# Two-layer graph transformer with edge features, then gated expert MLPs

A Trainium2 kernel in raw Bass, and a series of changes to it. Each change is traced through the code, then its result is given.

The kernel projects node blocks into key/value, query and skip tables, runs attention over 392 tiles of 128 edges, merges the partial sums across tiles and finishes with a gate and expert MLPs. In `edge_pass` the tiles are handled as 28 halves of seven pairs, and stage `u` starts half `u` while it finishes half `u - 1`. For each pair the tensor engine forms edge features in PSUM, the scalar engine copies them into `work`, gpsimd adds gathered key and value rows, and the vector engine computes logits and weighted values, with the maxima taken once per half. The tensor engine then sums per segment, the scalar engine copies the sums into `res`, and the sync engine stores them to the `part` table. Most buffers are double-buffered by half parity or by pair slot, and hand-written semaphore counts order everything.

## The inputs

The reference program's inputs, by name, type and shape:

~~~text
x: float32 [3125, 256]
src: int32 [50000]
dst: int32 [50000]
edge_attr_194: float32 [50000, 194]
L0_gnn_Wq1: float32 [256, 256]
L0_gnn_bq1: float32 [256]
L0_gnn_Wk1: float32 [256, 256]
L0_gnn_bk1: float32 [256]
L0_gnn_Wv1: float32 [256, 256]
L0_gnn_bv1: float32 [256]
L0_gnn_We1: float32 [194, 256]
L0_gnn_Ws1: float32 [256, 256]
L0_gnn_bs1: float32 [256]
L0_gnn_Wq2: float32 [256, 256]
L0_gnn_bq2: float32 [256]
L0_gnn_Wk2: float32 [256, 256]
L0_gnn_bk2: float32 [256]
L0_gnn_Wv2: float32 [256, 256]
L0_gnn_bv2: float32 [256]
L0_gnn_We2: float32 [194, 256]
L0_gnn_Ws2: float32 [256, 256]
L0_gnn_bs2: float32 [256]
L0_ffn_Wg: float32 [256, 8]
L0_ffn_bg: float32 [8]
L0_ffn_W1: float32 [8, 256, 512]
L0_ffn_b1: float32 [8, 512]
L0_ffn_W2: float32 [8, 512, 256]
L0_ffn_b2: float32 [8, 256]
~~~

## The kernel

This version passes the check below. Parts that the changes do not touch are left out, as marked.

~~~python
from contextlib import ExitStack
import numpy as np
import concourse.bass as bass
from concourse import mybir
from concourse.alu_op_type import AluOpType as ALU
P = 128
N, D, H, C = 3125, 256, 4, 64
NB = -(-N // P)
NP = NB * P
E_REAL, ED = 50000, 194
G = 14
PAIRS = G // 2
T = 392
HALVES = T // G
EDGES = T * P
ED0, ED1 = P, ED - P
HW = C + 1
ROW = H * HW + H
MAXAT = H * HW
SLOT = 4 + 2 * D
KAT, VAT = 4, 4 + D
NULL = EDGES
CH, CR = 4, T // 4
XN, XD, XH = 8, 256, 512
HC = XH // P
GT = 5
GN = GT * P
LOW = -1e30
INV = 1.0 / 8.0
EPS = 1e-5
ACT = mybir.ActivationFunctionType
AX = mybir.AxisListType
# ... lines 33 to 35 left out
U32 = mybir.dt.uint32
ds = bass.ds
class Chain:
    def __init__(self, eng, sem, passed=None):
        self.eng, self.sem, self.passed, self.base, self.n = eng, sem, passed, 0, 0
    def after(self, ins, alone=False):
# ... lines 42 to 47 left out
def wait_alone(eng, sem, value, passed):
    eng.wait_ge(sem, value)
    eng.sem_inc(passed, 1)
def kernel_program(nc, a):
    with ExitStack() as ctx:
        dram = lambda name, shape: nc.dram_tensor(name, shape, F32, kind="Internal").ap()
        tables = {"kv": dram("kv_table", (NP, 2 * D)), "q": dram("q_table", (NP, D)),
                  "skip": dram("skip_table", (NP, D)), "part": dram("partials", (EDGES + 1 + T, ROW))}
        keep = lambda name, shape, dt=F32: ctx.enter_context(nc.sbuf_tensor(name, shape, dt))
# ... lines 57 to 80 left out
def setup(nc, a, tables, k):
    with ExitStack() as ctx:
        sb = lambda name, shape, dt=F32: ctx.enter_context(nc.sbuf_tensor("su_" + name, shape, dt))
        sem = lambda name: ctx.enter_context(nc.semaphore("su_" + name))
# ... lines 85 to 90 left out
        U = 8
# ... lines 92 to 100 left out
        ps = ctx.enter_context(nc.psum_tensor("su_ps", [P, 512], F32))
        ps2 = ctx.enter_context(nc.psum_tensor("su_ps2", [P, 512], F32))
        ps3 = ctx.enter_context(nc.psum_tensor("su_ps3", [P, 512], F32))
# ... lines 104 to 107 left out
        def _(sp):
            sp.dma_start(dcol[:], a["dst_cols"]).then_inc(s_in, 16)
            for h in range(H):
                sp.dma_start(drow[h * G:(h + 1) * G], a["dst"].rearrange("(u t e) -> t u e", t=G, e=P)
                             ).then_inc(s_in, 16)
            sp.dma_start(dlb[:], a["dst_last"][None, :].to_broadcast([CR, T])).then_inc(s_in, 16)
            sp.dma_start(dlc[:], a["dst_last_cols"]).then_inc(s_in, 16)
            sp.dma_start(dl4[:], a["dst_last"][None, :].to_broadcast([H, T])).then_inc(s_in, 16)
            sp.wait_ge(s_null, 2)
            sp.dma_start(tables["part"][NULL:NULL + 1], null[:]).then_inc(s_nulled, 16)
            sp.wait_ge(s_nulled, 16)
        @block.gpsimd
        def _(pool):
            c = Chain(pool, s_pool)
            c.after(nc.gpsimd.memset(k["ident"][:], 0.0))
            c.after(nc.gpsimd.affine_select(out=k["ident"][:], in_=k["ident"][:], compare_op=ALU.not_equal,
                                            fill=1.0, base=0, pattern=[[-1, P]], channel_multiplier=1))
            c.after(nc.gpsimd.memset(ones[:], 1.0))
            c.after(nc.gpsimd.affine_select(out=tri[:], in_=ones[:], compare_op=ALU.is_ge, fill=0.0, base=0,
                                            pattern=[[1, P]], channel_multiplier=-1))
            c.after(nc.gpsimd.iota(iota_p[:], pattern=[[1, P]], base=0, channel_multiplier=0,
                                   allow_small_or_imprecise_dtypes=True))
            c.after(nc.gpsimd.memset(k["chain_mask"][:], 1.0))
            c.after(nc.gpsimd.affine_select(out=k["chain_mask"][:], in_=k["chain_mask"][:],
                                            compare_op=ALU.is_ge, fill=0.0, base=0,
                                            pattern=[[-CR, CH], [1, T]], channel_multiplier=-1))
            c.after(nc.gpsimd.memset(k["head_row"][:], 0.0))
            c.after(nc.gpsimd.affine_select(out=k["head_row"][:], in_=k["head_row"][:], compare_op=ALU.not_equal,
                                            fill=1.0, base=0, pattern=[[-1, H], [0, CR]], channel_multiplier=1))
        @block.vector
        def _(v):
# ... lines 139 to 141 left out
            c.after(nc.vector.memset(zero[:], 0.0))
            v.wait_ge(s_in, 16 * 8)
            c.after(nc.vector.tensor_copy(k["dst_col"][:], dcol[:]))
            c.after(nc.vector.tensor_single_scalar(lo_i[:], dcol[:], P - 1, ALU.bitwise_and))
# ... lines 146 to 156 left out
            with v.Fori(1, T // U) as it:
                for i in range(U):
                    v.wait_ge(s_mm, it * U + (i - U + 1))
                    nc.vector.tensor_scalar(hot_lo[:, i], iota_b[:], lo[:, ds(it * U + i, 1)], None, ALU.is_equal
                                            ).then_inc(s_hot, 1)
# ... lines 162 to 202 left out
        def _(te):
            def count(n, i):
                te.wait_ge(s_hot, n + 2)
                hi_rows = hot_hi[:, n] if isinstance(n, int) else hot_hi[:, ds(n, 1)].rearrange("p t n -> p (t n)")
                nc.tensor.matmul(ps[:, 0:NB], hot_lo[:, i], hi_rows, start=first(n), stop=last(n)).then_inc(s_mm, 1)
            first = lambda n: isinstance(n, int) and n == 0
            last = lambda n: isinstance(n, int) and n == T - 1
            for i in range(U):
                count(i, i)
            with te.Fori(1, T // U - 1) as it:
                for i in range(U):
                    count(it * U + i, i)
            for i in range(U):
                count(T - U + i, i)
            te.wait_ge(s_cnt, 1)
            nc.tensor.matmul(ps2[:, 0:NB], tri[:], cnt[:], start=True, stop=True).then_inc(s_cum, 1)
            nc.tensor.matmul(ps3[:, 0:NB], ones[:], cnt[:], start=True, stop=True).then_inc(s_cum, 1)
def each(eng, step):
    step(0, 0, 1)
    step(1, 1, 1)
    step(2, 0, 2)
    with eng.Fori(1, (NB - 1) // 2) as it:
        step(it * 2 + 1, 1, it + 1)
        step(it * 2 + 2, 0, it + 2)
def later(j):
    return not isinstance(j, int) or j >= 2
def block_of(ap, j):
    if isinstance(j, int):
        return ap[:, j]
    return ap[:, ds(j, 1)].rearrange("p o d -> p (o d)")
def blocks(table):
    return table.rearrange("(b p) d -> p b d", p=P)
def rows_of(table, j):
    return table[ds(j * P, P)] if not isinstance(j, int) else table[j * P:(j + 1) * P]
def node_blocks(nc, a, tables, k, kind):
    gather, proj, norm = kind != "first", kind != "last", kind != "middle"
    layer = 1 if kind == "first" else 2
    with ExitStack() as ctx:
        sb = lambda name, shape, dt=F32: ctx.enter_context(nc.sbuf_tensor(kind + "_" + name, shape, dt))
        sem = lambda name: ctx.enter_context(nc.semaphore(kind + "_" + name))
        ps_turn = ctx.enter_context(nc.psum_tensor(kind + "_turn", [P, 2, 512], F32))
        ps_out = ctx.enter_context(nc.psum_tensor(kind + "_out", [P, 2, 2, 512], F32))
# ... lines 245 to 257 left out
        if norm:
            xin = k["x1"] if kind == "last" else sb("x", [P, NB, D])
            stats, mv, rs, std = sb("stats", [P, 6]), sb("mv", [P, 2]), sb("rs", [P, 1]), sb("std", [P, 1])
            s_var, s_std = sem("var"), sem("std")
        if proj:
            w, bias = sb("w", [P, 2, 4 * D]), sb("bias", [P, 4 * D])
            outs = sb("outs", [P, 2, 4 * D])
            s_st = [sem(f"stored{i}") for i in range(2)]
        else:
            wg, bg, b2 = sb("wg", [P, 2, XN]), sb("bg", [P, XN]), sb("b2", [XN, D])
            sco, top = sb("sco", [P, XN]), sb("top", [P, 8])
            at_i, at_f, iota = sb("at_i", [P, 8], U32), sb("at_f", [P, 8]), sb("iota", [P, XN])
            hit, gT = sb("hit", [P, 2, XN]), sb("gT", [XN, P])
            s_iota, s_gate, s_hit, s_hitT, s_gT, s_mb, s_x1 = (
                sem(n) for n in ("iota", "gvec", "hit", "hitT", "gT", "maskb2", "x1"))
        loads = 16 * (int(norm) + int(gather))
        block = ctx.enter_context(nc.Block())
        @block.sync
        def _(sp):
            if proj:
                sp.dma_start(w[:], a[f"w{layer}"].rearrange("(c p) n -> p c n", p=P)).then_inc(s_w, 16)
                sp.dma_start(bias[:], a[f"bias{layer}"][None, :].to_broadcast([P, 4 * D])).then_inc(s_w, 16)
            else:
                sp.dma_start(wg[:], a["wg"].rearrange("(c p) n -> p c n", p=P)).then_inc(s_w, 16)
                sp.dma_start(bg[:], a["bg"][None, :].to_broadcast([P, XN])).then_inc(s_w, 16)
                sp.dma_start(b2[:], a["b2"]).then_inc(s_w, 16)
            for part_of, lo, hi in ((0, 0, 3), (1, 3, NB)):
                if norm:
                    sp.dma_start(xin[:, lo:hi], blocks(a["x"])[:, lo:hi]).then_inc(s_in[part_of], 16)
                if gather:
                    sp.dma_start(skip[:, lo:hi], blocks(tables["skip"])[:, lo:hi]).then_inc(s_in[part_of], 16)
            def store(j, s):
                sp.wait_ge(s_out, j + 1)
                for t, c0, c1 in (("kv", 0, 2 * D), ("q", 2 * D, 3 * D), ("skip", 3 * D, 4 * D)):
                    sp.dma_start(rows_of(tables[t], j), outs[:, s, c0:c1]).then_inc(s_st[s], 16)
            if proj:
                each(sp, lambda j, s, use: store(j, s))
                sp.wait_ge(s_st[0], 48 * (NB // 2 + 1))
                sp.wait_ge(s_st[1], 48 * (NB // 2))
        @block.gpsimd
        def _(pool):
            if kind == "last":
                nc.gpsimd.iota(iota[:], pattern=[[1, XN]], base=0, channel_multiplier=0,
                               allow_small_or_imprecise_dtypes=True).then_inc(s_iota, 1)
            if gather:
                def step(j, s, use):
                    if later(j):
                        pool.wait_ge(s_z, j - 1)
                    col = slice(j, j + 1) if isinstance(j, int) else ds(j, 1)
                    nc.gpsimd.tensor_copy(idx[:, s, 0:1], k["row_end"][:, col]).then_inc(s_idx, 1)
                    nc.gpsimd.tensor_copy(idx[:, s, 1:2], k["row_before"][:, col]).then_inc(s_idx, 1)
                    wait_alone(pool, s_idx, j * 2 + 2, s_ppassed)
                    for r in range(2):
                        nc.gpsimd.indirect_dma_start(
                            part[:, s, r], None, tables["part"],
                            bass.IndirectOffsetOnAxis(idx[:, s, r:r + 1], 0)).then_inc(s_part[s], 16)
                each(pool, step)
        FRONT = {"first": 3, "middle": 6, "last": 11}[kind]
        BACK = 6
        @block.vector
        def _(v):
            c = Chain(v, s_vec, s_passed)
            def front(j, s, use):
                c.base, c.n = j * FRONT, 0
                if isinstance(j, int) and j == 0:
                    v.wait_ge(s_in[0], loads)
                if later(j):
                    v.wait_ge(s_turn, j - 1)
                src = block_of(xin, j) if norm else None
                if gather:
                    v.wait_ge(s_part[s], use * 32)
                    c.after(nc.vector.tensor_tensor(mx[:], part[:, s, 0, MAXAT:ROW], part[:, s, 1, MAXAT:ROW],
                                                    ALU.max))
# ... lines 331 to 343 left out
                    if kind == "middle":
                        nc.vector.tensor_tensor(z[:, s], joined[:], block_of(skip, j), ALU.add).then_inc(s_z, 1)
                    else:
                        c.after(nc.vector.tensor_tensor(joined[:], joined[:], block_of(skip, j), ALU.add))
                        c.after(nc.vector.tensor_tensor(src, joined[:], src, ALU.add), alone=True)
                if norm:
                    c.after(nc.vector.bn_stats(stats[:], src), alone=True)
                    c.after(nc.vector.bn_aggr(mv[:], stats[:]))
                    nc.vector.tensor_scalar(rs[:], mv[:, 1:2], EPS, None, ALU.add).then_inc(s_var, 1)
                    v.wait_ge(s_std, j + 1)
                    c.after(nc.vector.reciprocal(rs[:], std[:]))
                    nc.vector.tensor_scalar(z[:, s], src, mv[:, 0:1], rs[:, 0:1], ALU.subtract, ALU.mult
                                            ).then_inc(s_z, 1)
                assert c.n == FRONT, c.n
            def back_proj(j, s, use):
                v.wait_ge(s_mm, j + 1)
                if later(j):
                    v.wait_ge(s_st[s], (use - 1) * 48)
                nc.vector.tensor_tensor(outs[:, s], ps_out[:, s].rearrange("p b n -> p (b n)"), bias[:], ALU.add
                                        ).then_inc(s_out, 1)
            def back_gate(j, s, use):
                v.wait_ge(s_mm, j + 1)
                g.base, g.n = j * BACK, 0
# ... lines 367 to 377 left out
                nc.vector.tensor_tensor(block_of(k["x1"], j), block_of(k["x1"], j), ps_out[:, s, 1, 0:D], ALU.add
                                        ).then_inc(s_x1, 1)
            v.wait_ge(s_w, 32 if proj else 48)
            if not proj:
                g = Chain(v, s_gate, s_passed)
# ... lines 383 to 387 left out
            back(0, 0, 1)
            v.wait_ge(s_in[1], loads)
            front(3, 1, 2)
            back(1, 1, 1)
# ... lines 392 to 400 left out
        @block.scalar
        def _(act):
            def step(j, s, use):
                if gather:
                    act.wait_ge(s_dm, j + 1)
                    nc.scalar.activation(sc[:], dm[:], ACT.Exp, scale=INV).then_inc(s_sc, 1)
                if norm:
                    act.wait_ge(s_var, j + 1)
                    nc.scalar.activation(std[:], rs[:], ACT.Sqrt).then_inc(s_std, 1)
                act.wait_ge(s_turn, j + 1)
                turned = ps_turn[:, s, 0:D].rearrange("p (c n) -> p c n", c=2)
                if kind == "last":
                    nc.scalar.copy(k["xfT"][:, :, ds(j * P, P) if not isinstance(j, int) else slice(j * P, j * P + P)], turned)
                if later(j):
                    act.wait_ge(s_mm, j - 1)
                nc.scalar.activation(zT[:, s], turned, ACT.Relu if kind == "middle" else ACT.Copy
                                     ).then_inc(s_zT, 1)
            each(act, step)
        @block.tensor
        def _(te):
            def turn(j, s):
                te.wait_ge(s_z, j + 1)
                if later(j):
                    te.wait_ge(s_zT, j - 1)
                nc.tensor.transpose(ps_turn[:, s, 0:P], z[:, s, 0:P], k["ident"][:])
                nc.tensor.transpose(ps_turn[:, s, P:D], z[:, s, P:D], k["ident"][:]).then_inc(s_turn, 1)
            def products(j, s):
                te.wait_ge(s_zT, j + 1)
                if later(j):
                    te.wait_ge(s_out if proj else s_x1, j - 1)
                if proj:
                    for b in range(2):
                        for c in range(2):
                            mm = nc.tensor.matmul(ps_out[:, s, b], zT[:, s, c], w[:, c, b * 512:(b + 1) * 512],
                                                  start=(c == 0), stop=(c == 1))
                    mm.then_inc(s_mm, 1)
                else:
                    for c in range(2):
                        mm = nc.tensor.matmul(ps_out[:, s, 0, 0:XN], zT[:, s, c], wg[:, c],
                                              start=(c == 0), stop=(c == 1))
                    mm.then_inc(s_mm, 1)
                    te.wait_ge(s_hit, j + 1)
                    nc.tensor.transpose(ps_out[0:XN, s, 0, P:2 * P], hit[:, 0], k["ident"][:]).then_inc(s_hitT, 1)
                    te.wait_ge(s_gT, j + 1)
                    nc.tensor.matmul(ps_out[:, s, 1, 0:D], gT[:], b2[:], start=True, stop=True).then_inc(s_mb, 1)
            te.wait_ge(s_w, 32 if proj else 48)
            turn(0, 0)
            turn(1, 1)
            products(0, 0)
            turn(2, 0)
            products(1, 1)
            turn(3, 1)
            products(2, 0)
            with te.Fori(1, (NB - 1) // 2 - 1) as it:
                turn(it * 2 + 2, 0)
                products(it * 2 + 1, 1)
                turn(it * 2 + 3, 1)
                products(it * 2 + 2, 0)
            turn(NB - 1, 0)
            products(NB - 2, 1)
            products(NB - 1, 0)
def edge_pass(nc, a, tables, k, layer):
    with ExitStack() as ctx:
        nm = f"e{layer}_"
        sb = lambda name, shape, dt=F32: ctx.enter_context(nc.sbuf_tensor(nm + name, shape, dt))
        sem = lambda name: ctx.enter_context(nc.semaphore(nm + name))
        ps = lambda name, shape: ctx.enter_context(nc.psum_tensor(nm + name, shape, F32))
# ... lines 468 to 470 left out
        we = sb("we", [P, 2, D])
        ft = sb("ft", [P, 2, 2, G * P])
        si, qi = sb("si", [P, 2, G], I32), sb("qi", [P, 2, G], I32)
        drow = sb("drow", [P, 2, G * P], I32)
        work = sb("work", [P, 2, G, SLOT])
        qg, prod = sb("qg", [P, 2, 2, D]), sb("prod", [P, 2, 2, D])
        lg, mT = sb("lg", [P, 2, H, G]), sb("mT", [4 * G, 2, P])
        diff = sb("diff", [P, H, G])
        seg = sb("seg", [P, 2, 2, P])
        res = sb("res", [P, 2, G, ROW])
        s_w, s_zero, s_e, s_ee, s_prod, s_lg, s_lT, s_scan, s_mT, s_diff, s_w8, s_seg, s_wv, s_sum, s_res, s_max, s_mcol = (
            sem(n) for n in ("weights", "zeroed", "e", "eInSbuf", "prod", "logits", "turned", "scan", "maxT",
                             "diff", "expw", "seg", "weighted", "sums", "res", "maxBack", "maxcol"))
        s_ld = [sem(f"loaded{i}") for i in range(2)]
        s_tpassed, s_ppassed = sem("tpassed"), sem("ppassed")
        s_dr = [sem(f"drow{i}") for i in range(2)]
        s_g = [sem(f"gathered{i}") for i in range(2)]
        s_st = [sem(f"stored{i}") for i in range(2)]
        block = ctx.enter_context(nc.Block())
        LD = 64
        def stages(eng, stage):
            stage(0, 0, 0, True, False)
            stage(1, 1, 0, True, True)
            stage(2, 0, 1, True, True)
            with eng.Fori(1, HALVES // 2 - 1) as i:
                stage(i * 2 + 1, 1, i, True, True)
                stage(i * 2 + 2, 0, i + 1, True, True)
            stage(HALVES - 1, 1, HALVES // 2 - 1, True, True)
            stage(HALVES, 0, HALVES // 2, False, True)
        def stored(par, half2):
            return half2 - 1 if par == 0 else half2
        def pair_slot(par, p):
            return (PAIRS * par + p) % 2
        def pair_use(par, half2, p):
            return half2 * PAIRS + ((PAIRS * par + p) // 2 + 1)
        @block.sync
        def _(sp):
            w_dram = a[f"we{layer}"]
            sp.wait_ge(s_zero, 2)
            sp.dma_start(we[:, 0], w_dram[0:ED0]).then_inc(s_w, 16)
            sp.dma_start(we[0:ED1, 1], w_dram[ED0:ED]).then_inc(s_w, 16)
            def cols(ap, u, n):
                return ap[:, u * n:(u + 1) * n] if isinstance(u, int) else ap[:, ds(u * n, n)]
            def load(u, par):
                sp.dma_start(ft[:, par, 0], cols(a["ft"][0:ED0], u, G * P)).then_inc(s_ld[par], 16)
                sp.dma_start(ft[0:ED1, par, 1], cols(a["ft"][ED0:ED], u, G * P)).then_inc(s_ld[par], 16)
                sp.dma_start(si[:, par], cols(a["src_cols"], u, G)).then_inc(s_ld[par], 16)
                sp.dma_start(qi[:, par], cols(a["dst_cols"], u, G)).then_inc(s_ld[par], 16)
            def stage(u, par, half2, has_a, has_c):
                if isinstance(u, int) and u == 0:
                    load(0, 0)
                if has_c:
                    sp.wait_ge(s_lg, u * PAIRS)
                if has_a and not (isinstance(u, int) and u == HALVES - 1):
                    load(u + 1, 1 - par)
                if has_a:
                    if not (isinstance(u, int) and u < 2):
                        sp.wait_ge(s_seg, (u - 1) * PAIRS)
                    row = a["dst"][u * G * P:(u + 1) * G * P] if isinstance(u, int) else a["dst"][ds(u * G * P, G * P)]
                    sp.dma_start(drow[:, par], row[None, :].to_broadcast([P, G * P])).then_inc(s_dr[par], 16)
                if has_c:
                    sp.wait_ge(s_res, u * PAIRS)
                    sp.wait_ge(s_mcol, u)
                    lo = (u - 1) * (G * P)
                    rows = tables["part"][lo:lo + G * P] if isinstance(u, int) else tables["part"][ds(lo, G * P)]
                    sp.dma_start(rows.rearrange("(t p) w -> p t w", p=P), res[:, 1 - par]).then_inc(s_st[1 - par], 16)
            stages(sp, stage)
            for i in range(2):
                sp.wait_ge(s_st[i], 16 * (HALVES // 2))
        @block.gpsimd
        def _(pool):
            nc.gpsimd.memset(we[:], 0.0).then_inc(s_zero, 1)
            nc.gpsimd.memset(ft[:, :, 1], 0.0).then_inc(s_zero, 1)
            def stage(u, par, half2, has_a, has_c):
                if not has_a:
                    return
                wait_alone(pool, s_ld[par], half2 * LD + LD, s_ppassed)
                for p in range(PAIRS):
                    slot = pair_slot(par, p)
                    pair = u * PAIRS + p
                    if not isinstance(u, int) or pair >= 2:
                        wait_alone(pool, s_prod, pair - 1, s_ppassed)
                    for i in range(2):
                        nc.gpsimd.indirect_dma_start(
                            qg[:, slot, i], None, tables["q"],
                            bass.IndirectOffsetOnAxis(qi[:, par, 2 * p + i:2 * p + i + 1].bitcast(U32), 0)
                        ).then_inc(s_g[slot], 16)
                    wait_alone(pool, s_ee, pair + 1, s_ppassed)
                    for i in range(2):
                        nc.gpsimd.indirect_dma_start(
                            work[:, par, 2 * p + i, KAT:SLOT], None, tables["kv"],
                            bass.IndirectOffsetOnAxis(si[:, par, 2 * p + i:2 * p + i + 1].bitcast(U32), 0),
                            compute_op=ALU.add).then_inc(s_g[slot], 16)
            stages(pool, stage)
        @block.tensor
        def _(te):
            te.wait_ge(s_w, 32)
            def features(u, par, half2, p):
                pair = u * PAIRS + p
                if not isinstance(u, int) or pair >= 2:
                    te.wait_ge(s_ee, pair - 1)
                for i in range(2):
                    t = 2 * p + i
                    for c in range(2):
                        mm = nc.tensor.matmul(ps_e[:, pair_slot(par, p), i], ft[:, par, c, t * P:(t + 1) * P],
                                              we[:, c], start=(c == 0), stop=(c == 1))
                mm.then_inc(s_e, 1)
            def sums(u, par, p):
                pair = (u - 1) * PAIRS + p
                slot = pair_slot(1 - par, p)
                te.wait_ge(s_seg, pair + 1)
                te.wait_ge(s_wv, pair + 1)
                if not isinstance(u, int) or pair >= 2:
                    te.wait_ge(s_res, pair - 1)
                for i in range(2):
                    mm = nc.tensor.matmul(ps_s[:, slot, i, 0:MAXAT], seg[:, slot, i],
                                          work[:, 1 - par, 2 * p + i, 0:MAXAT], start=True, stop=True)
                mm.then_inc(s_sum, 1)
            def stage(u, par, half2, has_a, has_c):
                if has_a:
                    te.wait_ge(s_ld[par], half2 * LD + LD)
                    features(u, par, half2, 0)
                    features(u, par, half2, 1)
                if has_c:
                    wait_alone(te, s_lg, u * PAIRS, s_tpassed)
                    nc.tensor.transpose(ps_l[0:4 * G, 0:P], lg[:, 1 - par].rearrange("p h t -> p (h t)"),
                                        k["ident"][:]).then_inc(s_lT, 1)
                    te.wait_ge(s_mcol, u - 1)
                    wait_alone(te, s_mT, u, s_tpassed)
                    nc.tensor.transpose(ps_m[:, 0:4 * G], mT[:, 1], k["ident"][0:4 * G, 0:4 * G]).then_inc(s_max, 1)
                for p in range(PAIRS):
                    if has_a and p + 2 < PAIRS:
                        features(u, par, half2, p + 2)
                    if has_c:
                        sums(u, par, p)
            stages(te, stage)
        @block.scalar
        def _(act):
            def copy_e(u, par, p):
                pair = u * PAIRS + p
                act.wait_ge(s_e, pair + 1)
                if not isinstance(u, int) or u >= 2:
                    act.wait_ge(s_sum, pair - 2 * PAIRS + 1)
                nc.scalar.copy(
                    work[:, par, 2 * p:2 * p + 2, KAT:SLOT].rearrange("p t (o d) -> p t o d", o=2),
                    ps_e[:, pair_slot(par, p), :, None, :].to_broadcast([P, 2, 2, D])).then_inc(s_ee, 1)
            def stage(u, par, half2, has_a, has_c):
                if has_a:
                    copy_e(u, par, 0)
                    copy_e(u, par, 1)
                if has_c:
                    act.wait_ge(s_diff, u)
                    nc.scalar.activation(work[:, 1 - par, :, C:MAXAT:HW], diff[:].rearrange("p h t -> p t h"),
                                         ACT.Exp, scale=INV).then_inc(s_w8, 1)
                for p in range(PAIRS):
                    if has_a and p + 2 < PAIRS:
                        copy_e(u, par, p + 2)
                    if has_c:
                        pair = (u - 1) * PAIRS + p
                        act.wait_ge(s_sum, pair + 1)
                        if p == 0 and not (isinstance(u, int) and u < 3):
                            act.wait_ge(s_st[1 - par], stored(par, half2) * 16)
                        nc.scalar.copy(res[:, 1 - par, 2 * p:2 * p + 2, 0:MAXAT],
                                       ps_s[:, pair_slot(1 - par, p), :, 0:MAXAT]).then_inc(s_res, 1)
            stages(act, stage)
        @block.vector
        def _(v):
            def logits(u, par, p):
                pair = u * PAIRS + p
                slot = pair_slot(par, p)
                v.wait_ge(s_prod, pair + 1)
                nc.vector.tensor_reduce(lg[:, par, :, 2 * p:2 * p + 2].rearrange("p h t -> p t h"),
                                        prod[:, slot].rearrange("p t (h c) -> p t h c", h=H), AX.X, ALU.add
                                        ).then_inc(s_lg, 1)
            def product(u, par, half2, p):
                slot = pair_slot(par, p)
                v.wait_ge(s_g[slot], pair_use(par, half2, p) * 64)
                if not isinstance(u, int) or u * PAIRS + p >= 2:
                    v.wait_ge(s_lg, u * PAIRS + p - 1)
                nc.vector.tensor_tensor(prod[:, slot], work[:, par, 2 * p:2 * p + 2, KAT:VAT], qg[:, slot], ALU.mult
                                        ).then_inc(s_prod, 1)
            def maxima(u, par, half2):
                half = slice(u - 1, u) if isinstance(u, int) else ds(u - 1, 1)
                new_f = k["new_fwd"][:, half].rearrange("p o e -> p (o e)")
                new_b = k["new_bwd"][:, half].rearrange("p o e -> p (o e)")
                v.wait_ge(s_lT, u)
                nc.vector.tensor_tensor_scan(mT[:, 0, ::-1], new_f, ps_l[0:4 * G, 0:P], LOW, ALU.add, ALU.max
                                             ).then_inc(s_scan, 1)
                v.wait_ge(s_scan, u)
                nc.vector.tensor_tensor_scan(mT[:, 1, ::-1], new_b, mT[:, 0], LOW, ALU.add, ALU.max
                                             ).then_inc(s_mT, 1)
                v.wait_ge(s_max, u)
                col = ps_m[:, 0:4 * G].rearrange("p (h t) -> p h t", h=H)
                nc.vector.tensor_tensor(diff[:], lg[:, 1 - par], col, ALU.subtract).then_inc(s_diff, 1)
                if not (isinstance(u, int) and u < 3):
                    v.wait_ge(s_st[1 - par], stored(par, half2) * 16)
                nc.vector.tensor_copy(res[:, 1 - par, :, MAXAT:ROW], col.rearrange("p h t -> p t h")
                                      ).then_inc(s_mcol, 1)
            def weigh(u, par, p):
                pair = (u - 1) * PAIRS + p
                slot = pair_slot(1 - par, p)
                n = (u - 1) * G + 2 * p
                own = k["dst_col"][:, n:n + 2] if isinstance(u, int) else k["dst_col"][:, ds(n, 2)]
                if not isinstance(u, int) or pair >= 2:
                    v.wait_ge(s_sum, pair - 1)
                nc.vector.tensor_tensor(
                    seg[:, slot], drow[:, 1 - par, 2 * p * P:(2 * p + 2) * P].rearrange("p (t e) -> p t e", t=2),
                    own.unsqueeze(2).to_broadcast([P, 2, P]), ALU.is_equal).then_inc(s_seg, 1)
                rows = work[:, 1 - par, 2 * p:2 * p + 2, 0:MAXAT].rearrange("p t (h c) -> p t h c", h=H)
                nc.vector.tensor_tensor(
                    rows[:, :, :, 0:C], work[:, 1 - par, 2 * p:2 * p + 2, VAT:SLOT].rearrange(
                        "p t (h c) -> p t h c", h=H),
                    rows[:, :, :, C:HW].to_broadcast([P, 2, H, C]), ALU.mult).then_inc(s_wv, 1)
            def stage(u, par, half2, has_a, has_c):
                if has_c:
                    maxima(u, par, half2)
                    v.wait_ge(s_w8, u)
                    v.wait_ge(s_dr[1 - par], dr_use(par, half2) * 16)
                for p in range(PAIRS):
                    if has_c:
                        weigh(u, par, p)
                    if has_a:
                        product(u, par, half2, p)
                        if p >= 1:
                            logits(u, par, p - 1)
                if has_a:
                    logits(u, par, PAIRS - 1)
            def dr_use(par, half2):
                return half2 if par == 0 else half2 + 1
            stages(v, stage)
def chain_pass(nc, a, tables, k, layer):
    with ExitStack() as ctx:
        nm = f"c{layer}_"
        sb = lambda name, shape, dt=F32: ctx.enter_context(nc.sbuf_tensor(nm + name, shape, dt))
        sem = lambda name: ctx.enter_context(nc.semaphore(nm + name))
        ps = lambda name, shape: ctx.enter_context(nc.psum_tensor(nm + name, shape, F32))
# ... lines 707 to 716 left out
        def _(sp):
            rows = tables["part"][0:EDGES].rearrange("(c r p) w -> p r c w", c=CH, p=P)
            sp.dma_start(last[:], rows[P - 1]).then_inc(s_in, 16)
            sp.wait_ge(s_out, CH)
            sp.wait_ge(s_m, 1)
            sp.dma_start(tables["part"][NULL + 1:NULL + 1 + T].rearrange("(c r) w -> r c w", c=CH), out[:]
                         ).then_inc(s_st, 16)
            sp.wait_ge(s_st, 16)
        @block.tensor
        def _(te):
            te.wait_ge(s_in, 16)
            for c in range(CH):
                tr = nc.tensor.transpose(ps_t[0:H, c * CR:(c + 1) * CR], last[:, c, MAXAT:ROW],
                                         k["ident"][0:CR, 0:CR])
            tr.then_inc(s_t, 1)
            te.wait_ge(s_run, 1)
            for c in range(CH):
                tr = nc.tensor.transpose(ps_r[0:CR, c * H:(c + 1) * H], run[:, c * CR:(c + 1) * CR],
                                         k["ident"][0:H, 0:H])
            tr.then_inc(s_r, 1)
            for h in range(H):
                if h >= 2:
                    te.wait_ge(s_arg, h - 1)
                nc.tensor.matmul(ps_b[0:CR, h % 2, 0:T], k["head_row"][:, h], run[:], start=True, stop=True
                                 ).then_inc(s_b, 1)
            te.wait_ge(s_wgt, H)
            for c in range(CH):
                if c >= 2:
                    te.wait_ge(s_out, c - 1)
                for h in range(H):
                    for e in range(c + 1):
                        mm = nc.tensor.matmul(ps_o[0:CR, c % 2, h * HW:(h + 1) * HW],
                                              wgt[:, h, e, c * CR:(c + 1) * CR],
                                              last[:, e, h * HW:(h + 1) * HW], start=(e == 0), stop=(e == c))
                mm.then_inc(s_o, 1)
        @block.vector
        def _(v):
            v.wait_ge(s_t, 1)
            nc.vector.tensor_tensor_scan(run[:], k["chain_new"][:], ps_t[0:H, 0:T], LOW, ALU.add, ALU.max
                                         ).then_inc(s_run, 1)
            v.wait_ge(s_r, 1)
            nc.vector.tensor_copy(out[:, :, MAXAT:ROW], ps_r[0:CR, 0:CH * H].rearrange("p (c h) -> p c h", c=CH)
                                  ).then_inc(s_m, 1)
            def mask(h):
                v.wait_ge(s_exp, h + 1)
                nc.vector.tensor_tensor(wgt[:, h], wgt[:, h], k["chain_mask"][:], ALU.mult).then_inc(s_wgt, 1)
            for h in range(H):
                v.wait_ge(s_b, h + 1)
                for e in range(CH):
                    ins = nc.vector.tensor_scalar(wgt[:, h, e], ps_b[0:CR, h % 2, 0:T],
                                                  last[:, e, MAXAT + h:MAXAT + h + 1], 0.0,
                                                  ALU.subtract, ALU.max)
                ins.then_inc(s_arg, 1)
                if h:
                    mask(h - 1)
            mask(H - 1)
        @block.scalar
        def _(act):
            for h in range(H):
                act.wait_ge(s_arg, h + 1)
                nc.scalar.activation(wgt[:, h], wgt[:, h], ACT.Exp, scale=-INV).then_inc(s_exp, 1)
            for c in range(CH):
                act.wait_ge(s_o, c + 1)
                nc.scalar.copy(out[:, c, 0:MAXAT], ps_o[0:CR, c % 2, 0:MAXAT]).then_inc(s_out, 1)
def experts(nc, a, k):
    with ExitStack() as ctx:
        sb = lambda name, shape, dt=F32: ctx.enter_context(nc.sbuf_tensor("x_" + name, shape, dt))
        sem = lambda name: ctx.enter_context(nc.semaphore("x_" + name))
        ps = lambda name, shape: ctx.enter_context(nc.psum_tensor("x_" + name, shape, F32))
# ... lines 786 to 805 left out
        def _(sp):
            sp.dma_start(b1[:], a["b1_cols"]).then_inc(s_b1, 16)
            def turn(n, s, use, g, e):
                if not isinstance(n, int):
                    sp.wait_ge(s_y, n * GT - GT)
                one = (lambda ap: ap[e]) if isinstance(e, int) else (
                    lambda ap: ap[ds(e, 1)].rearrange("o r c -> (o r) c"))
                sp.dma_start(w1[:, s], one(a["w1x"]).rearrange("(c p) h -> p c h", p=P)).then_inc(s_wt[s], 16)
                sp.dma_start(w2[:, s], one(a["w2x"]).rearrange("(c p) d -> p c d", p=P)).then_inc(s_wt[s], 16)
            turns(sp, turn)
            sp.wait_ge(s_acc, groups * XN * GT)
            full = N // P
            sp.dma_start(a["out"][0:full * P].rearrange("(b p) d -> p b d", p=P), k["x1"][:, 0:full]
                         ).then_inc(s_out, 16)
            sp.dma_start(a["out"][full * P:N], k["x1"][0:N - full * P, full]).then_inc(s_out, 16)
            sp.wait_ge(s_out, 32)
        @block.tensor
        def _(te):
            def turn(n, s, use, g, e):
                te.wait_ge(s_wt[s], use * 32 + 32)
                for hc in range(HC):
                    if not isinstance(n, int) or n * HC + hc >= 2:
                        te.wait_ge(s_hid, n * HC + hc - 1)
                    for half in range(2):
                        for c in range(2):
                            cols = slice(half * hn, half * hn + hn) if isinstance(g, int) else ds(g * GN + half * hn, hn)
                            mm = nc.tensor.matmul(ps_h[:, hc % 2, half, 0:hn], w1[:, s, c, hc * P:(hc + 1) * P],
                                                  k["xfT"][:, c, cols], start=(c == 0), stop=(c == 1))
                    mm.then_inc(s_h, 1)
                te.wait_ge(s_hid, n * HC + HC)
                for b in range(GT):
                    slot = (s * GT + b) % 2
                    if not isinstance(n, int) or n * GT + b >= 2:
                        te.wait_ge(s_acc, n * GT + b - 1)
                    for hc in range(HC):
                        mm = nc.tensor.matmul(ps_y[:, slot, 0:XD], hid[:, s, hc, b * P:(b + 1) * P], w2[:, s, hc],
                                              start=(hc == 0), stop=(hc == HC - 1))
                    mm.then_inc(s_y, 1)
            turns(te, turn)
        @block.scalar
        def _(act):
            act.wait_ge(s_b1, 16)
            def turn(n, s, use, g, e):
                for hc in range(HC):
                    act.wait_ge(s_h, n * HC + hc + 1)
                    if hc == 0 and not isinstance(n, int):
                        act.wait_ge(s_y, n * GT - GT)
                    col = slice(e * HC + hc, e * HC + hc + 1) if isinstance(e, int) else ds(e * HC + hc, 1)
                    nc.scalar.activation(hid[:, s, hc].rearrange("p (o n) -> p o n", o=2), ps_h[:, hc % 2, :, 0:hn],
                                         ACT.Gelu, bias=b1[:, col]).then_inc(s_hid, 1)
            turns(act, turn)
        @block.vector
        def _(v):
            def turn(n, s, use, g, e):
                for b in range(GT):
                    v.wait_ge(s_y, n * GT + b + 1)
                    blk = g * GT + b
                    x1 = block_of(k["x1"], blk)
                    m = block_of(k["gate"], blk)
                    if not isinstance(n, int) or n > 0:
                        v.wait_ge(s_acc, n * GT + b - GT + 1)
                    m = m[:, e:e + 1] if isinstance(e, int) else m[:, ds(e, 1)]
                    nc.vector.scalar_tensor_tensor(out=x1, in0=ps_y[:, (s * GT + b) % 2, 0:XD], scalar=m, in1=x1,
                                                   op0=ALU.mult, op1=ALU.add).then_inc(s_acc, 1)
            turns(v, turn)
def kernel(x, src, dst, edge_attr_194, **w):
# ... lines 872 to 894 left out
    aps = {n[3:]: nc.dram_tensor(n, v.shape, mybir.dt.from_np(v.dtype), kind="ExternalInput").ap()
           for n, v in arrays.items()}
    aps["out"] = nc.dram_tensor("out", (N, D), F32, kind="ExternalOutput").ap()
# ... lines 898 to 901 left out
~~~

## The check

Each version is built for the chip and then run in the instruction-level simulator with its race detector on. The run must end, and the outputs must be finite and agree with the reference within bounds. A version can fail by a data race (a PSUM bank conflict among them), a semaphore race, a deadlock, NaN or inf, wrong values, a read of memory that it has not written, or a refusal by the build. The simulator fills memory that was never written with NaN and refuses most reads of bytes that still belong to an earlier tile.

## Change 1, to the kernel above

~~~diff
--- before.py
+++ after.py
@@ -499,6 +499,8 @@
             stage(HALVES, 0, HALVES // 2, False, True)
         def stored(par, half2):
             return half2 - 1 if par == 0 else half2
+        def has_next(u):
+            return not (isinstance(u, int) and u == HALVES - 1)
         def pair_slot(par, p):
             return (PAIRS * par + p) % 2
         def pair_use(par, half2, p):
@@ -587,10 +589,10 @@
                                           work[:, 1 - par, 2 * p + i, 0:MAXAT], start=True, stop=True)
                 mm.then_inc(s_sum, 1)
             def stage(u, par, half2, has_a, has_c):
-                if has_a:
-                    te.wait_ge(s_ld[par], half2 * LD + LD)
-                    features(u, par, half2, 0)
-                    features(u, par, half2, 1)
+                if isinstance(u, int) and u == 0:
+                    te.wait_ge(s_ld[0], LD)
+                    features(0, 0, 0, 0)
+                    features(0, 0, 0, 1)
                 if has_c:
                     wait_alone(te, s_lg, u * PAIRS, s_tpassed)
                     nc.tensor.transpose(ps_l[0:4 * G, 0:P], lg[:, 1 - par].rearrange("p h t -> p (h t)"),
@@ -615,9 +617,9 @@
                     work[:, par, 2 * p:2 * p + 2, KAT:SLOT].rearrange("p t (o d) -> p t o d", o=2),
                     ps_e[:, pair_slot(par, p), :, None, :].to_broadcast([P, 2, 2, D])).then_inc(s_ee, 1)
             def stage(u, par, half2, has_a, has_c):
-                if has_a:
-                    copy_e(u, par, 0)
-                    copy_e(u, par, 1)
+                if isinstance(u, int) and u == 0:
+                    copy_e(0, 0, 0)
+                    copy_e(0, 0, 1)
                 if has_c:
                     act.wait_ge(s_diff, u)
                     nc.scalar.activation(work[:, 1 - par, :, C:MAXAT:HW], diff[:].rearrange("p h t -> p t h"),
@@ -625,6 +627,8 @@
                 for p in range(PAIRS):
                     if has_a and p + 2 < PAIRS:
                         copy_e(u, par, p + 2)
+                    elif has_a and has_next(u):
+                        copy_e(u + 1, 1 - par, p + 2 - PAIRS)
                     if has_c:
                         pair = (u - 1) * PAIRS + p
                         act.wait_ge(s_sum, pair + 1)
~~~

The scalar engine issues `copy_e` for the next half's first two pairs at the end of the current stage, and the tensor engine's opening `features` calls are kept only for half 0. Two things are to be checked: whether every `s_e` count that `copy_e` awaits is supplied by a `features` call, and whether `s_sum` guards `work[:, 1 - par]` until its readers finish.

Each `features` call adds one to `s_e`. In half 0 the tensor engine issues pairs 0 and 1 first and pairs 2 to 6 in the `p` loop, which brings `s_e` to 7. In stage 1 its loop starts with `features(u, par, half2, p + 2)` at `p` = 0, which is pair 9. No call produces pairs 7 and 8.

The scalar engine, still in stage 0 at `p` = 5, runs `copy_e(u + 1, 1 - par, p + 2 - PAIRS)` for pair 7 and waits for `s_e` at 8. It has made seven copies, so `s_ee` is 7. That is enough for half 0's logits, so the tensor engine gets past its transposes in stage 1. Pair 9 then waits for `s_ee` at `pair - 1` = 8. Only `copy_e` raises `s_ee`, and only `features` raises `s_e`: each engine waits for the other's eighth increment.

The `s_sum` guard is sound: `pair - 2 * PAIRS + 1` names the `sums` call that last read the same slots, and half 1 finds `work[:, 1]` unused. It cannot release the circle.

Verdict: it deadlocks.

Result: the version deadlocked.

~~~text
DeadlockException: Deadlock detected!
simulate(): machine quiescent with 33 timeline(s) still parked — deadlock:
  core 0 I-1022: parked on SemWait { wait: SyncWait { sync_type: semaphore, id: 127, ant_name: Some("e1_eInSbuf"), wait_mode: sem_ge_imm, wait_value: Some(8), wait_reg: None }, receive_overhead_ns: 8 }
  core 0 I-1685: parked on DeviceAcquire { device: Engine { engine: PE, component: WAIT_STAGE }, role: OTHER, parts: DeviceParts { mask: 65535, mode: 0 } }
  core 0 I-1685: parked on SemWait { wait: SyncWait { sync_type: semaphore, id: 127, ant_name: Some("e1_eInSbuf"), wait_mode: sem_ge_imm, wait_value: Some(8), wait_reg: None }, receive_overhead_ns: 29 }
  core 0 I-1686: parked on DeviceAcquire { device: Engine { engine: PE, component: WAIT_STAGE }, role: OTHER, parts: DeviceParts { mask: 65535, mode: 0 } }
[cut]
~~~

## Change 2, to the kernel above

~~~diff
--- before.py
+++ after.py
@@ -499,6 +499,8 @@
             stage(HALVES, 0, HALVES // 2, False, True)
         def stored(par, half2):
             return half2 - 1 if par == 0 else half2
+        def has_next(u):
+            return not (isinstance(u, int) and u == HALVES - 1)
         def pair_slot(par, p):
             return (PAIRS * par + p) % 2
         def pair_use(par, half2, p):
@@ -587,10 +589,10 @@
                                           work[:, 1 - par, 2 * p + i, 0:MAXAT], start=True, stop=True)
                 mm.then_inc(s_sum, 1)
             def stage(u, par, half2, has_a, has_c):
-                if has_a:
-                    te.wait_ge(s_ld[par], half2 * LD + LD)
-                    features(u, par, half2, 0)
-                    features(u, par, half2, 1)
+                if isinstance(u, int) and u == 0:
+                    te.wait_ge(s_ld[0], LD)
+                    features(0, 0, 0, 0)
+                    features(0, 0, 0, 1)
                 if has_c:
                     wait_alone(te, s_lg, u * PAIRS, s_tpassed)
                     nc.tensor.transpose(ps_l[0:4 * G, 0:P], lg[:, 1 - par].rearrange("p h t -> p (h t)"),
@@ -601,6 +603,10 @@
                 for p in range(PAIRS):
                     if has_a and p + 2 < PAIRS:
                         features(u, par, half2, p + 2)
+                    elif has_a and has_next(u):
+                        if p + 2 == PAIRS:
+                            te.wait_ge(s_ld[1 - par], (half2 + par) * LD + LD)
+                        features(u + 1, 1 - par, half2 + par, p + 2 - PAIRS)
                     if has_c:
                         sums(u, par, p)
             stages(te, stage)
@@ -615,9 +621,9 @@
                     work[:, par, 2 * p:2 * p + 2, KAT:SLOT].rearrange("p t (o d) -> p t o d", o=2),
                     ps_e[:, pair_slot(par, p), :, None, :].to_broadcast([P, 2, 2, D])).then_inc(s_ee, 1)
             def stage(u, par, half2, has_a, has_c):
-                if has_a:
-                    copy_e(u, par, 0)
-                    copy_e(u, par, 1)
+                if isinstance(u, int) and u == 0:
+                    copy_e(0, 0, 0)
+                    copy_e(0, 0, 1)
                 if has_c:
                     act.wait_ge(s_diff, u)
                     nc.scalar.activation(work[:, 1 - par, :, C:MAXAT:HW], diff[:].rearrange("p h t -> p t h"),
@@ -625,6 +631,8 @@
                 for p in range(PAIRS):
                     if has_a and p + 2 < PAIRS:
                         copy_e(u, par, p + 2)
+                    elif has_a and has_next(u):
+                        copy_e(u + 1, 1 - par, p + 2 - PAIRS)
                     if has_c:
                         pair = (u - 1) * PAIRS + p
                         act.wait_ge(s_sum, pair + 1)
~~~

Both `features` and `copy_e` for the next half's first two pairs move into the last two pair steps of the current stage. Two things are to be checked: whether the wait for `(half2 + par) * LD + LD` on `s_ld[1 - par]` matches the next half's load at either parity, and whether the early `copy_e` writes `work[:, 1 - par]` only after `sums` has read those slots.

Each `load` issues four transfers, 64 on `s_ld`, and stage `u` carries `half2` = `u // 2`. After an even `u` = 2h comes half h of parity 1; after an odd `u` = 2h + 1 comes half h + 1 of parity 0. `half2 + par` gives h and h + 1, so the threshold is the full count through `load(u + 1, 1 - par)`. The sync engine issues that load once `s_lg` reaches `u * PAIRS`, which only halves up to `u - 1` feed. The early pairs also wait for the copies of pairs 5 and 6 of half `u`, made at `p` = 3 and 4. `has_next` stops at half 27, so each pair is produced and copied once, in order.

For early pair q, 0 or 1, `copy_e` waits for `s_sum` at `(u + 1) * PAIRS` + q - 13, which is `(u - 1) * PAIRS` + q + 1. That is the increment of `sums(u, par, p)` at `p` = q, the last reader of those slots; it waited for `s_wv`, so `weigh` has read them too. It is issued at `p` = 0 or 1, ahead of the copies at 5 and 6. Half 1 writes `work[:, 1]` for the first time.

Verdict: it passes the check.

Result: the version passed the check.

## Change 3, on top of change 2

~~~diff
--- before.py
+++ after.py
@@ -14,6 +14,7 @@
 HALVES = T // G
 EDGES = T * P
 ED0, ED1 = P, ED - P
+ED1_MANY = 64
 HW = C + 1
 ROW = H * HW + H
 MAXAT = H * HW
@@ -487,7 +488,7 @@
         s_g = [sem(f"gathered{i}") for i in range(2)]
         s_st = [sem(f"stored{i}") for i in range(2)]
         block = ctx.enter_context(nc.Block())
-        LD = 64
+        LD = 16 * (2 * PAIRS + 3)
         def stages(eng, stage):
             stage(0, 0, 0, True, False)
             stage(1, 1, 0, True, True)
@@ -511,34 +512,44 @@
             sp.wait_ge(s_zero, 2)
             sp.dma_start(we[:, 0], w_dram[0:ED0]).then_inc(s_w, 16)
             sp.dma_start(we[0:ED1, 1], w_dram[ED0:ED]).then_inc(s_w, 16)
-            def cols(ap, u, n):
-                return ap[:, u * n:(u + 1) * n] if isinstance(u, int) else ap[:, ds(u * n, n)]
-            def load(u, par):
-                sp.dma_start(ft[:, par, 0], cols(a["ft"][0:ED0], u, G * P)).then_inc(s_ld[par], 16)
-                sp.dma_start(ft[0:ED1, par, 1], cols(a["ft"][ED0:ED], u, G * P)).then_inc(s_ld[par], 16)
-                sp.dma_start(si[:, par], cols(a["src_cols"], u, G)).then_inc(s_ld[par], 16)
-                sp.dma_start(qi[:, par], cols(a["dst_cols"], u, G)).then_inc(s_ld[par], 16)
+            def cols(ap, u, step, lo, n):
+                return ap[:, u * step + lo:u * step + lo + n] if isinstance(u, int) else ap[:, ds(u * step + lo, n)]
+            def load(u, par, parts):
+                for p in parts:
+                    lo, n = p * 2 * P, 2 * P
+                    src = lambda r0, r1: cols(a["ft"][r0:r1], u, G * P, lo, n)
+                    sp.dma_start(ft[:, par, 0, lo:lo + n], src(0, ED0)).then_inc(s_ld[par], 16)
+                    sp.dma_start(ft[0:ED1_MANY, par, 1, lo:lo + n], src(ED0, ED0 + ED1_MANY)).then_inc(s_ld[par], 16)
+                if 0 in parts:
+                    sp.dma_start(ft[ED1_MANY:ED1, par, 1], cols(a["ft"][ED0 + ED1_MANY:ED], u, G * P, 0, G * P)
+                                 ).then_inc(s_ld[par], 16)
+                    sp.dma_start(si[:, par], cols(a["src_cols"], u, G, 0, G)).then_inc(s_ld[par], 16)
+                    sp.dma_start(qi[:, par], cols(a["dst_cols"], u, G, 0, G)).then_inc(s_ld[par], 16)
             def stage(u, par, half2, has_a, has_c):
                 if isinstance(u, int) and u == 0:
-                    load(0, 0)
+                    load(0, 0, range(PAIRS))
                 if has_c:
                     sp.wait_ge(s_lg, u * PAIRS)
-                if has_a and not (isinstance(u, int) and u == HALVES - 1):
-                    load(u + 1, 1 - par)
-                if has_a:
-                    if not (isinstance(u, int) and u < 2):
-                        sp.wait_ge(s_seg, (u - 1) * PAIRS)
-                    row = a["dst"][u * G * P:(u + 1) * G * P] if isinstance(u, int) else a["dst"][ds(u * G * P, G * P)]
-                    sp.dma_start(drow[:, par], row[None, :].to_broadcast([P, G * P])).then_inc(s_dr[par], 16)
-                if has_c:
-                    sp.wait_ge(s_res, u * PAIRS)
-                    sp.wait_ge(s_mcol, u)
-                    lo = (u - 1) * (G * P)
-                    rows = tables["part"][lo:lo + G * P] if isinstance(u, int) else tables["part"][ds(lo, G * P)]
-                    sp.dma_start(rows.rearrange("(t p) w -> p t w", p=P), res[:, 1 - par]).then_inc(s_st[1 - par], 16)
+                for p in range(PAIRS):
+                    if has_a and has_next(u) and 2 * p < PAIRS:
+                        load(u + 1, 1 - par, range(2 * p, min(2 * p + 2, PAIRS)))
+                    if has_a and p == 4:
+                        if not (isinstance(u, int) and u < 2):
+                            sp.wait_ge(s_seg, (u - 1) * PAIRS)
+                        row = a["dst"][u * G * P:(u + 1) * G * P] if isinstance(u, int) else a["dst"][
+                            ds(u * G * P, G * P)]
+                        sp.dma_start(drow[:, par], row[None, :].to_broadcast([P, G * P])).then_inc(s_dr[par], 16)
+                    if has_c:
+                        sp.wait_ge(s_res, (u - 1) * PAIRS + (p + 1))
+                        if p == 0:
+                            sp.wait_ge(s_mcol, u)
+                        lo, n = (u - 1) * (G * P) + p * 2 * P, 2 * P
+                        rows = tables["part"][lo:lo + n] if isinstance(u, int) else tables["part"][ds(lo, n)]
+                        sp.dma_start(rows.rearrange("(t p) w -> p t w", p=P), res[:, 1 - par, 2 * p:2 * p + 2]
+                                     ).then_inc(s_st[1 - par], 16)
             stages(sp, stage)
             for i in range(2):
-                sp.wait_ge(s_st[i], 16 * (HALVES // 2))
+                sp.wait_ge(s_st[i], 16 * PAIRS * (HALVES // 2))
         @block.gpsimd
         def _(pool):
             nc.gpsimd.memset(we[:], 0.0).then_inc(s_zero, 1)
@@ -637,7 +648,7 @@
                         pair = (u - 1) * PAIRS + p
                         act.wait_ge(s_sum, pair + 1)
                         if p == 0 and not (isinstance(u, int) and u < 3):
-                            act.wait_ge(s_st[1 - par], stored(par, half2) * 16)
+                            act.wait_ge(s_st[1 - par], stored(par, half2) * (16 * PAIRS))
                         nc.scalar.copy(res[:, 1 - par, 2 * p:2 * p + 2, 0:MAXAT],
                                        ps_s[:, pair_slot(1 - par, p), :, 0:MAXAT]).then_inc(s_res, 1)
             stages(act, stage)
@@ -671,7 +682,7 @@
                 col = ps_m[:, 0:4 * G].rearrange("p (h t) -> p h t", h=H)
                 nc.vector.tensor_tensor(diff[:], lg[:, 1 - par], col, ALU.subtract).then_inc(s_diff, 1)
                 if not (isinstance(u, int) and u < 3):
-                    v.wait_ge(s_st[1 - par], stored(par, half2) * 16)
+                    v.wait_ge(s_st[1 - par], stored(par, half2) * (16 * PAIRS))
                 nc.vector.tensor_copy(res[:, 1 - par, :, MAXAT:ROW], col.rearrange("p h t -> p t h")
                                       ).then_inc(s_mcol, 1)
             def weigh(u, par, p):
~~~

In `edge_pass`, the `ft` loads and `res` stores are split into per-pair transfers interleaved on the sync queue, with `LD` and the `s_st` thresholds rescaled. Two things are to be checked: whether the transfers per half add up to `LD` on `s_ld` and `16 * PAIRS` on `s_st`, and whether the new order of `s_res`, `s_mcol` and `s_seg` waits leaves every engine able to proceed.

`load` issues two transfers per pair and three more when `0 in parts`. Steps `p` = 0 to 3 pass pairs 0-1, 2-3, 4-5 and 6, so a half gets 14 + 3 = 17 transfers, 272 = `LD`. Rows 0 to 63 of the second chunk go per pair and rows 64 and 65 in one transfer, which covers `ED1` = 66. Seven stores of 16 make 112 = `16 * PAIRS`, and each parity has 14 halves, as the final wait says. Each store waits for its own pair's `s_res`, and for the `s_mcol` that covers the maxima columns.

The last `ft` part is issued at `p` = 3, after `s_res` at `(u - 1) * PAIRS` + 3. That needs `sums` 0 to 2 of stage `u`, which the tensor engine issues before its `s_ld` wait at `p` = 5. `s_mcol` at `u` comes from `maxima`, whose `s_st` threshold counts only stores of earlier stages. The `s_seg` wait for `(u - 1) * PAIRS` is met by stage `u - 1`, and this `drow` is read only in stage `u + 1`. No wait closes on itself.

Verdict: it passes the check.

Result: the version passed the check.

## Change 4, on top of change 3

~~~diff
--- before.py
+++ after.py
@@ -648,7 +648,7 @@
                         pair = (u - 1) * PAIRS + p
                         act.wait_ge(s_sum, pair + 1)
                         if p == 0 and not (isinstance(u, int) and u < 3):
-                            act.wait_ge(s_st[1 - par], stored(par, half2) * (16 * PAIRS))
+                            act.wait_ge(s_st[1 - par], stored(par, half2) * 16)
                         nc.scalar.copy(res[:, 1 - par, 2 * p:2 * p + 2, 0:MAXAT],
                                        ps_s[:, pair_slot(1 - par, p), :, 0:MAXAT]).then_inc(s_res, 1)
             stages(act, stage)
~~~

The scalar engine's wait on `s_st[1 - par]` before its first `res` copy of a half drops from `16 * PAIRS` to 16 per earlier half. Two things are to be checked: whether the full-count wait in `maxima` reaches that copy through `s_seg`, `s_wv` and `s_sum`, and whether all earlier stores from `res[:, 1 - par]` have finished before the scalar engine overwrites it.

In stage `u` the vector engine runs `maxima` before any `weigh`. There it waits for `s_st[1 - par]` at `stored(par, half2) * (16 * PAIRS)` and then copies `col` into `res`. The first `weigh` follows on the same queue, which the Trainium skill's page "PSUM — Partial Sum Buffer" calls strict FIFO, and it raises `s_seg` and `s_wv` to `(u - 1) * PAIRS + 1`. `sums` waits for both before it raises `s_sum`. The scalar engine issues `act.wait_ge(s_sum, pair + 1)` ahead of its own `s_st` wait and its copy, so the full count reaches it through this chain.

A half makes seven stores of 16, that is 112, and `stored` counts the earlier halves of the same parity. At `u` = 3 it is 1: all seven stores of half 0 out of `res[:, 0]`. The next stores on that semaphore wait for this stage's `s_res` and `s_mcol`, so they cannot fill the count. Every earlier store has finished when the copy starts, and the threshold of 16 per half is already met. For `u` below 3 each `res` side is used for the first time.

Verdict: it passes the check.

Result: the version passed the check.
